# A change to a kernel

A Trainium2 kernel in Tile for eight cores. Each change is traced through the code before it is run; then its result is given, and at the end why.

## The inputs

From the reference program:

~~~python
kernel_name = 'mk_prb_d1_jaxref_r4_53ed4b'
~~~

The reference program's inputs, by name, type and shape, before any split over the cores:

~~~text
L0_attn_x: bfloat16 [4, 2048, 256]
L0_attn_w_in: bfloat16 [768, 256]
L0_attn_b_in: bfloat16 [768]
L0_attn_w_out: bfloat16 [256, 256]
L0_attn_b_out: bfloat16 [256]
L0_ffn_router_w: bfloat16 [32, 256]
L0_ffn_router_b: bfloat16 [32]
L0_ffn_weights1: bfloat16 [32, 256, 64]
L0_ffn_bias1: bfloat16 [32, 64]
L0_ffn_weights2: bfloat16 [32, 64, 256]
L0_ffn_bias2: bfloat16 [32, 256]
~~~

## The kernel

This version passes the check below.

~~~python
import numpy as np
from concourse import mybir, bass
from concourse.libnrt import get_dma_mask_from_physical, PhysicalAddress, logical_to_physical_core_id
BF = mybir.dt.bfloat16
F16 = mybir.dt.float16
F32 = mybir.dt.float32
U16 = mybir.dt.uint16
I32 = mybir.dt.int32
ET = mybir.EngineType
OP = mybir.AluOpType
AF = mybir.ActivationFunctionType
AX = mybir.AxisListType
C = 48
E = 32
NS = E * C
NT = 1024
NEG = -1.0e9
BIG = 1.0e30
ENG = dict(zip("adg", ("xev01 xev00 xev10 xev11 ohtc0 xnev00 xnev01 ohtc1 idxd0 ve0 xnev11 ye0011 ye0000 ye0111 ye0100 ye0101 qe1 ye1000 ye1001 ye1010 ye1011 ye1111 ye1110 ye1100 mte0 ve1 ote0 ote1", "xn02 z0 xn01 xn03 xn00 sl0 cs0 xn12 xn13 xn10 sl1 xnev10 cs1 qe0 idxd1 ye0010 ye0001 ye0110 ye1101 poe mte1", "ta0 tb0 ta1 tb1 z1 dd0 oht0 oht1 dd1 xn11")))
ENG = {n: k for k, v in ENG.items() for n in v.split()}
STORES = "o02 o01 o03 r02 r01 r03 o11 o12 o13 r11 r12 o00 r13 o10 r00 r10"
ORDER = """
w4 bn00 bn01 bn03 wrt xtr01 bn02 wrc xtr00 xev01 gate sum w1 ag0 sumc xtr10 bn12 std0 xtr11 w3 bn11
xev00 bn10 bn13 xev10 ta0 lg0 rstd0 ag1 pw0 tb0 xev11 tu0 pw1 xn02 ta1 pwe01 z0 lg1 w4 std1 xn01 mx0
pwe00 tu1 tb1 pwe11 oh0 pwe02 xn03 z1 rank0 xn00 pwe10 ohtr0 dd0 rm0 ohtc0 xntr00 mx1 pwe12 oht0 rk0
xntr01 w1 oh1 xnev00 q480 rank1 oht1 kd0 xnev01 cn rstd1 idx0 dd1 sl0 cm bqp ca ohtr1 vm0 xn11 i160
ohtc1 flm kd1 rep0 cs0 qm0 xn12 idxd0 rm1 ve0 xn13 g00 rk1 km0 xn10 q481 xntr11 idx1 xnev11 ovf ke0
g01 xntr10 i161 sl1 f100 xnev10 cs1 qe0 rep1 f101 rl00 idxd1 g10 icm1 f2001 rl01 idxc1 f2000 ye0011
ye0010 icm0 f2011 ye0000 idxc0 km1 g11 ye0001 ye0111 ye0110 sm0 ke1 f2010 mx03 qm1 ye0100 mx01
ye0101 f110 qe1 mx02 c0 mx00 sm1 rl10 f2100 mx13 f111 ye1000 mx11 ye1001 f2101 mx10 rl11 fn02 fn01
ye1010 out02 f2111 ye1011 out01 fn03 ye1111 X02 f2110 out03 X01 mt0 ye1110 ye1101 ye1100 X03 fn00
vm1 mte0 out00 c1 po mx12 ve1 pm0 poe mt1 w2 ex00 ex03 mte1 ex02 fn11 pm1 out11 ex01 X11 pv00 pv01
ex10 fn12 fn13 out12 ex13 pv02 pv10 pv03 out13 fn10 w1 ex11 X12 orc0 X13 onm0 ex12 pv11 pv13 out10
ot0 pv12 w1 ote0 orc1 onm1 pr0 ot1 w2 pra0 ote1 X00 pr1 pra1 X10
"""
def input_shard_spec():
    return {"L0_attn_x": (("core_a", "core_b"), "hbm", None)}
def _bf16_bits(a):
    u = np.ascontiguousarray(a, dtype=np.float32).view(np.uint32)
    return ((u + 0x7FFF + ((u >> 16) & 1)) >> 16).astype(np.uint16)
def _f16_bits(a):
    return np.ascontiguousarray(a, dtype=np.float16).view(np.uint16)
def _consts():
    p = np.arange(128)[:, None]
    q = np.arange(128)[None, :]
    one = np.ones((128, 1))
    parts = [
        ("ident", _bf16_bits(p == q), BF),
        ("tri", _bf16_bits(p < q), BF),
        ("desc", _f16_bits(one * (32 - np.arange(32))[None, :]), F16),
        ("e48", _f16_bits(one * (48 * np.arange(32))[None, :]), F16),
        ("i48", _f16_bits(one * np.arange(48)[None, :]), F16),
        ("tok", _f16_bits(p + 128 * np.arange(4)[None, :]), F16),
        ("m16", _f16_bits(p % 16 == q % 16), F16),
        ("a8", _f16_bits(p // 16 == np.arange(8)[None, :]), F16),
        ("mask", _bf16_bits(np.where(q <= p % 32, 0.0, NEG)[:, 0:32]), BF),
        ("maskT", _bf16_bits(np.where(p % 32 <= q, 0.0, NEG)[:, 0:32]), BF),
        ("qcon", _bf16_bits(np.where(p == 0, 1.0, (p < 4) & (q // 32 < p))), BF),
        ("kcon", _bf16_bits(np.where(p % 32 == 16, 1.0, np.where((p % 32 > 16) & (p % 32 < 20) & (p % 32 - 16 == q // 32), NEG, 0.0))), BF),
    ]
    off, cols = {}, []
    n = 0
    for name, a, dt in parts:
        off[name] = (n, a.shape[1], dt)
        cols.append(a)
        n += a.shape[1]
    return np.concatenate(cols, axis=1), off
def kernel(tc, ins, outs):
    nc = tc.nc
    out = outs[0]
    x = ins["L0_attn_x"]
    xv = x[:, :, :].rearrange("a n c -> (a n) c").rearrange("(s p j) c -> s p j c", p=128, j=4)
    outv = out[:, :, :].rearrange("b (s p j) c -> (b s) p j c", p=128, j=4).rearrange("(q t) p j c -> q t p j c", t=2)
    carr, coff = _consts()
    cdram = nc.inline_tensor(carr, name="consts47")
    selq = _bf16_bits(np.arange(16)[:, None] == (np.arange(16 * C)[None, :] // C))
    sdram = nc.inline_tensor(selq, name="selq47")
    crow = np.arange(512)[None, :] % 32
    qrows = nc.inline_tensor(_bf16_bits(crow == 17 + np.arange(3)[:, None]), name="qrows47")
    TT = nc.vector.tensor_tensor
    with tc.sbuf_pool(name="sb", bufs=1) as pool, tc.psum_pool(name="ps", bufs=1) as pp:
        every = [[pool.tile([128, 7, 256], BF, name=f"every{s}{j}") for j in range(4)] for s in range(2)]
        xt = pool.tile([128, 2, 4, 256], BF, name="xt")
        res = pool.tile([128, 2, 4, 256], BF, name="res")
        nA = coff["mask"][0]
        cstA = pool.tile([128, nA], U16, name="cstA")
        cstB = pool.tile([128, carr.shape[1] - nA], U16, name="cstB")
        ones = pool.tile([128, 128], BF, name="ones")
        def K(name):
            o, n, dt = coff[name]
            return (cstA[:, o:o + n] if o < nA else cstB[:, o - nA:o - nA + n]).bitcast(dt)
        def bank(dt=F32, tag="m"):
            return pp.tile([128, 512 if dt is F32 else 1024], dt, tag=tag, name=tag, bufs=1 if tag == "w" else 7)
        ident = K("ident")
        wr = pool.tile([32, 256], BF, name="wr")
        rb = pool.tile([128, 32], BF, name="rb")
        win = pool.tile([128, 6, 256], BF, name="win")
        wout = pool.tile([128, 2, 256], BF, name="wout")
        w1 = pool.tile([128, 32, 128], BF, name="w1")
        w2 = pool.tile([128, 16, 256], BF, name="w2")
        b1 = pool.tile([16, 128], BF, name="b1")
        selb = pool.tile([16, 16 * C], U16, name="selb")
        b2b = pool.tile([128, 4, 256], BF, name="b2b")
        bin_ = pool.tile([128, 768], BF, name="bin")
        bo = pool.tile([128, 256], BF, name="bo")
        gate = pool.tile([128, 128], BF, name="gate")
        epst = pool.tile([128, 1], F32, name="epst")
        dum = pool.tile([128, 1], F32, name="dum")
        xT = pool.tile([128, 2, 2, 512], BF, name="xT")
        xn = pool.tile([128, 2, 4, 256], BF, name="xn")
        S2 = range(2)
        xnT = [pool.tile([128, 512, 2], BF, name=f"xnT{s}") for s in S2]
        xs = [[pool.tile([128, NS // 2, 2], BF, name=f"xs{s}{h}") for h in S2] for s in S2]
        ys = [pool.tile([128, NS + 4, 2], BF, name=f"ys{s}") for s in S2]
        yt = [pool.tile([128, 516, 2], BF, name=f"yt{s}") for s in S2]
        h = [pool.tile([128, 16, C], BF, name=f"h{s}") for s in S2]
        idxd = [pool.tile([128, NS // 16], U16, name=f"idxd{s}") for s in S2]
        idxc = [pool.tile([128, 33], U16, name=f"idxc{s}") for s in S2]
        ohT = [pool.tile([128, 128], BF, name=f"ohT{s}") for s in S2]
        mv = [pool.tile([128, 4, 2], F32, name=f"mv{s}") for s in S2]
        lnv = [pool.tile([128, 4], F32, name=f"lnv{s}") for s in S2]
        rstd = [pool.tile([128, 4], F32, name=f"rstd{s}") for s in S2]
        std = [pool.tile([128, 4], F32, name=f"std{s}") for s in S2]
        st = [pool.tile([128, 4, 6], F32, name=f"st{s}") for s in S2]
        ta = [pool.tile([128, 4, 32], F32, name=f"ta{s}") for s in S2]
        tb = [pool.tile([128, 4, 32], F32, name=f"tb{s}") for s in S2]
        z = [pool.tile([128, 4, 32], F32, name=f"z{s}") for s in S2]
        oha = pool.tile([128, 2, 4, 32], BF, name="oha")
        oh = [oha[:, s] for s in S2]
        cnt = pool.tile([128, 8], F32, name="cnt")
        xz = [pool.tile([128, 4, 32], F32, name=f"xz{s}") for s in S2]
        oht = [pool.tile([128, 4, 32], F16, name=f"oht{s}") for s in S2]
        q48 = [pool.tile([128, 4, 48], F16, name=f"q48{s}") for s in S2]
        i16s = [pool.tile([16, NS // 16], F16, name=f"i16s{s}") for s in S2]
        cs = [pool.tile([128, 4, 8], F16, name=f"cs{s}") for s in S2]
        mx = [pool.tile([128, 4], F32, name=f"mx{s}") for s in S2]
        kd = [pool.tile([128, 4], F32, name=f"kd{s}") for s in S2]
        rk = [pool.tile([128, 2, 4], F32, name=f"rk") ][0]
        si = [pool.tile([128, 4], F32, name=f"si{s}") for s in S2]
        flag = pool.tile([128, 1], I32, name="flag")
        wrT = pool.tile([128, 2, 32], BF, name="wrT")
        sb_ = pool.tile([128, 32], F32, name="sbc")
        wq = pool.tile([128, 2, 16, 32], BF, name="wq")
        wk = pool.tile([128, 2, 16, 32], BF, name="wk")
        wv = pool.tile([128, 2, 256], BF, name="wv")
        woT = pool.tile([128, 2, 256], BF, name="woT")
        bqp = pool.tile([128, 16, 32], BF, name="bqp")
        xa0 = pool.tile([128, 2, 256], F32, name="xa0")
        qT = [pool.tile([128, 4, 128], BF, name=f"qT{s}") for s in S2]
        kT = [pool.tile([128, 4, 128], BF, name=f"kT{s}") for s in S2]
        va = [pool.tile([128, 16, 17], BF, name=f"va{s}") for s in S2]
        nm = [pool.tile([128, 4, 128], BF, name=f"nm{s}") for s in S2]
        qm = [pool.tile([128, 4, 128], BF, name=f"qm{s}") for s in S2]
        pe = [pool.tile([128, 16, 128], BF, name=f"pe{s}") for s in S2]
        rs = [pool.tile([128, 16], F32, name=f"rs{s}") for s in S2]
        ob = [pool.tile([128, 16, 16], BF, name=f"ob{s}") for s in S2]
        obT = [pool.tile([128, 2, 128], BF, name=f"obT{s}") for s in S2]
        def loads():
            w1v = w1[:].rearrange("p e (k h) -> p e k h", k=2)
            w1d_ = ins["L0_ffn_weights1"][:, :, :].rearrange("e (p k) h -> p e k h", k=2)
            w2d_ = ins["L0_ffn_weights2"][:, :, :].rearrange("(q r) h c -> (r h) q c", r=2)
            nc.sync.dma_start(out=xt[:, 0, 0:2], in_=xv[0][:, 0:2])
            nc.sync.dma_start(out=xt[:, 0, 2:4], in_=xv[0][:, 2:4])
            nc.vector.memset(bqp[:].bitcast(F32), 0.0)
            nc.vector.memset(bin_[:].bitcast(F32)[:, 256:384], 0.0)
            nc.scalar.dma_start(out=cstA[:], in_=cdram[:, 0:nA])
            nc.scalar.dma_start(out=wr[:], in_=ins["L0_ffn_router_w"][:, :])
            nc.scalar.dma_start(out=rb[:], in_=ins["L0_ffn_router_b"][:].partition_broadcast(128))
            nc.sync.dma_start(out=xt[:, 1], in_=xv[1])
            nc.sync.dma_start(out=cstB[:], in_=cdram[:, nA:])
            nc.sync.dma_start(out=bqp[1:4].bitcast(U16), in_=qrows[:, :].rearrange("r (h d) -> r h d", d=32))
            nc.sync.dma_start(out=bin_[0:1, :], in_=ins["L0_attn_b_in"][:].unsqueeze(0))
            nc.gpsimd.memset(epst[:], 1e-5)
            nc.gpsimd.memset(ones[:], 1.0)
            nc.scalar.preload_act_table_set("natural_log_exp_and_others")
            nc.scalar.dma_start(out=win[:], in_=ins["L0_attn_w_in"][:, :].rearrange("(i p) c -> p i c", p=128))
            nc.sync.dma_start(out=w1v[:, 0:16], in_=w1d_[:, 0:16])
            nc.gpsimd.dma_start(out=b1[:], in_=ins["L0_ffn_bias1"][:, :].rearrange("(q r) h -> q (r h)", r=2))
            nc.gpsimd.dma_start(out=selb[:], in_=sdram[:, :])
            nc.gpsimd.memset(bo[:].bitcast(F32), 0.0)
            nc.gpsimd.dma_start(out=bo[0:1, :], in_=ins["L0_attn_b_out"][:].unsqueeze(0))
            nc.gpsimd.memset(b2b[:].bitcast(F32), 0.0)
            nc.sync.dma_start(out=w2[:, 0:8], in_=w2d_[:, 0:8])
            nc.sync.dma_start(out=w1v[:, 16:32], in_=w1d_[:, 16:32])
            nc.sync.dma_start(out=w2[:, 8:16], in_=w2d_[:, 8:16])
            for j in range(4):
                nc.sync.dma_start(out=b2b[32 * j:32 * j + 32, j, :], in_=ins["L0_ffn_bias2"][:, :])
            nc.sync.dma_start(out=wout[:], in_=ins["L0_attn_w_out"][:, :].rearrange("(i p) c -> p i c", p=128))
        def memsets():
            f = lambda ap: nc.gpsimd.memset(ap, 0.0)
            f(wq[:].bitcast(F32)[:, :, :, 8:16])
            f(wk[:].bitcast(F32)[:, :, :, 8:16])
            for s in S2:
                nc.gpsimd.memset(idxc[s][:, 32:33], 0)
                f(nm[s][:].bitcast(F32))
                f(ys[s][:].bitcast(F32)[:, NS:NS + 4, 0])
                nc.gpsimd.memset(va[s][:, :, 16:17], 1.0)
        sh = [128, 4, 32]
        b3 = lambda a: a.unsqueeze(2).broadcast_to(sh)
        b2_ = lambda a: a.unsqueeze(1).broadcast_to(sh)
        ops = {}
        B = {}
        def V(n):
            return nc.gpsimd if ENG.get(n) == "g" else nc.vector
        def copy(n, out, in_):
            if ENG.get(n) == "d":
                nc.vector.tensor_copy(out, in_)
            else:
                nc.scalar.copy(out, in_)
        def op(name):
            def put(f):
                ops[name] = f
                return f
            return put
        def tr4(key, src):
            B[key] = bank(BF)
            for j in range(4):
                nc.tensor.transpose(B[key][:, 128 * j:128 * j + 128], src(j), ident)
        @op("wrt")
        def _():
            B["wr"] = bank(BF)
            for k in S2:
                nc.tensor.transpose(B["wr"][:, 32 * k:32 * k + 32], wr[:, k::2], ident[0:32, 0:32])
        @op("wrc")
        def _():
            nc.scalar.copy(wrT[:], B["wr"][:, 0:64].rearrange("p (k e) -> p k e", k=2))
        @op("sum")
        def _():
            B["sum"] = bank()
            for k in S2:
                nc.tensor.matmul(B["sum"][:, 0:32], lhsT=ones[:], rhs=wrT[:, k, :], start=(k == 0), stop=(k == 1))
        @op("sumc")
        def _():
            nc.scalar.copy(sb_[:], B["sum"][:, 0:32])
        def bn(s, j):
            nc.vector.bn_stats(out=st[s][:, j, :], in_=xt[:, s, j, :])
        def ag(s):
            for j in range(4):
                nc.vector.bn_aggr(out=mv[s][:, j, :], in_=st[s][:, j, :])
        def stds(s):
            nc.scalar.activation(lnv[s][:], mv[s][:, :, 1], AF.Ln, bias=epst[:])
            nc.scalar.activation(std[s][:], lnv[s][:], AF.Exp, scale=0.5)
        def r_rstd(s):
            nc.vector.reciprocal(rstd[s][:], std[s][:])
        lg = {}
        def logits(s):
            lg[s] = bank()
            for j in range(4):
                for k in S2:
                    nc.tensor.matmul(lg[s][:, 32 * j:32 * j + 32], lhsT=xT[:, k, s, 128 * j:128 * j + 128], rhs=wrT[:, k, :], start=(k == 0), stop=(k == 1))
        def r_ta(s):
            V(f"ta{s}").tensor_tensor(out=ta[s][:], in0=b2_(sb_[:]), in1=b3(mv[s][:, :, 0]), op=OP.mult)
        def r_tb(s):
            V(f"tb{s}").tensor_tensor(out=tb[s][:], in0=b2_(rb[:]), in1=b3(std[s][:]), op=OP.mult)
        def r_tu(s):
            TT(out=ta[s][:], in0=lg[s][:, 0:128].rearrange("p (j e) -> p j e", j=4), in1=ta[s][:], op=OP.subtract)
        def r_z(s):
            V(f"z{s}").tensor_tensor(out=z[s][:], in0=ta[s][:], in1=tb[s][:], op=OP.add)
        def r_mx(s):
            nc.vector.tensor_reduce(out=mx[s][:], in_=z[s][:], axis=AX.X, op=OP.max)
        def r_oh(s):
            TT(out=oh[s], in0=z[s][:], in1=b3(mx[s][:]), op=OP.is_equal)
        def r_oht(s):
            V(f"oht{s}").tensor_tensor(out=oht[s][:], in0=oh[s], in1=b3(K("tok")), op=OP.mult)
        rp = {}
        def rank_mm(s):
            rp[s] = bank()
            nc.tensor.matmul(rp[s][:, 0:128], lhsT=K("tri"), rhs=oh[s].rearrange("p j e -> p (j e)"), start=True, stop=False)
            for j in range(3):
                nc.tensor.matmul(rp[s][:, 32 * (j + 1):128], lhsT=ones[:], rhs=oh[s][:, j:j + 1, :].broadcast_to([128, 3 - j, 32]), start=False, stop=(j == 2))
        def r_rm(s):
            TT(out=xz[s][:], in0=oh[s], in1=rp[s][:, 0:128].rearrange("p (j e) -> p j e", j=4), op=OP.mult)
        def r_rk(s):
            nc.vector.tensor_reduce(out=rk[:, s, :], in_=xz[s][:], axis=AX.X, op=OP.add)
        def r_dd(s):
            V(f"dd{s}").tensor_tensor(out=ta[s][:], in0=oh[s], in1=b2_(K("e48")), op=OP.mult)
        def r_kd(s):
            nc.vector.tensor_reduce(out=kd[s][:], in_=ta[s][:], axis=AX.X, op=OP.add)
        def r_slot(s):
            V(f"sl{s}").tensor_tensor(out=si[s][:], in0=rk[:, s, :], in1=kd[s][:], op=OP.add)
        def r_q48(s):
            TT(out=q48[s][:], in0=K("i48").unsqueeze(1).broadcast_to([128, 4, 48]), in1=rk[:, s, :].unsqueeze(2).broadcast_to([128, 4, 48]), op=OP.is_equal)
        ip, p1 = {}, {}
        def idx_mm(s):
            p1[s] = bank()
            for r in range(3):
                for j in range(4):
                    nc.tensor.matmul(p1[s][0:16, 32 * r:32 * r + 32], lhsT=q48[s][:, j, 16 * r:16 * r + 16], rhs=oht[s][:, j, :], start=(j == 0), stop=(j == 3))
        def r_i16(s):
            nc.vector.tensor_scalar(out=i16s[s][:], in0=p1[s][0:16, 0:NS // 16], scalar1=511.0, scalar2=None, op0=OP.min)
        def rep_mm(s):
            ip[s] = bank()
            nc.tensor.matmul(ip[s][:, 0:NS // 16], lhsT=K("m16")[0:16, :], rhs=i16s[s][:], start=True, stop=True)
        def r_idx(s):
            copy(f"idxd{s}", idxd[s][:].rearrange("p (e r) -> p r e", r=3), ip[s][:, 0:NS // 16].rearrange("p (r e) -> p r e", r=3))
        def gather(s, hf):
            h2 = NS // 2
            nc.gpsimd.indirect_copy(xs[s][hf][:].bitcast(F32)[:, :, 0], xnT[s][:].bitcast(F32)[:, :, 0], idxd[s][:, h2 // 16 * hf:h2 // 16 * (hf + 1)], i_know_this_is_slow=True)
        def r_cs(s):
            V(f"cs{s}").tensor_tensor(out=cs[s][:], in0=K("a8").unsqueeze(1).broadcast_to([128, 4, 8]), in1=si[s][:].unsqueeze(2).broadcast_to([128, 4, 8]), op=OP.mult)
        ipc = {}
        def idxc_mm(s):
            ipc[s] = bank()
            nc.tensor.matmul(ipc[s][:, 0:32], lhsT=K("m16"), rhs=cs[s][:].rearrange("p j a -> p (j a)"), start=True, stop=True)
        def r_idxc(s):
            nc.vector.tensor_scalar(out=idxc[s][:, 0:32], in0=ipc[s][:, 0:32], scalar1=float(NS - 1), scalar2=0.0, op0=OP.min, op1=OP.max)
        def oh_tr(s):
            B["oh", s] = bank(BF)
            nc.tensor.transpose(B["oh", s][:, 0:128], oh[s].rearrange("p j e -> p (j e)"), ident)
        def oh_tc(s):
            copy(f"ohtc{s}", ohT[s][:], B["oh", s][:, 0:128])
        def r_xn(s, j):
            V(f"xn{s}{j}").tensor_scalar(out=xn[:, s, j, :], in0=xt[:, s, j, :], scalar1=mv[s][:, j, 0:1], scalar2=rstd[s][:, j:j + 1], op0=OP.subtract, op1=OP.mult)
        def f1(s, b):
            hp = B["h", s, b] = bank()
            nc.tensor.matmul(hp[:, 0:8 * C], lhsT=b1[:], rhs=selb[:, 8 * C * b:8 * C * b + 8 * C].bitcast(BF), start=True, stop=False)
            for o in range(8):
                for k in S2:
                    for par in S2:
                        e = 16 * b + 2 * o + par
                        nc.tensor.matmul(hp[64 * par:64 * par + 64, o * C:o * C + C], lhsT=w1[:, e, 64 * k:64 * k + 64], rhs=xs[s][b][:, (2 * o + par) * C:(2 * o + par) * C + C, k], start=False, stop=(o == 7 and k == 1))
        def relu(s, b):
            nc.scalar.activation(h[s][:, 8 * b:8 * b + 8, :], B["h", s, b][:, 0:8 * C].rearrange("p (a c) -> p a c", c=C), AF.Relu)
        def f2(s, b, hf):
            yp = B["y", s, b, hf] = [bank(), bank()]
            for o in range(8):
                for par in S2:
                    nc.tensor.matmul(yp[par][:, o * C:o * C + C], lhsT=w2[64 * par:64 * par + 64, 8 * b + o, 128 * hf:128 * hf + 128], rhs=h[s][64 * par:64 * par + 64, 8 * b + o, :], start=True, stop=True)
        def yev(s, b, hf, par):
            dst = ys[s][:, 0:NS, :].rearrange("p (q r c) f -> p q r c f", r=2, c=C)[:, 8 * b:8 * b + 8, par, :, hf]
            src = B["y", s, b, hf][par][:, 0:8 * C].rearrange("p (a c) -> p a c", c=C)
            copy(f"ye{s}{b}{hf}{par}", dst, src)
        def combine(s):
            nc.gpsimd.indirect_copy(yt[s][:].bitcast(F32)[:, :, 0], ys[s][:].bitcast(F32)[:, :, 0], idxc[s][:], i_know_this_is_slow=True)
        def fin(s, j):
            f = B["f", s, j] = bank()
            nc.tensor.matmul(f[:, 0:256], lhsT=ohT[s][:], rhs=b2b[:, j, :], start=True, stop=False)
            for hf in S2:
                nc.tensor.matmul(f[:, 128 * hf:128 * hf + 128], lhsT=yt[s][:, 128 * j:128 * j + 128, hf], rhs=gate[:], start=False, stop=(hf == 1))
        def out_(s, j):
            nc.vector.scalar_tensor_tensor(out=xa0[:, s, :] if j == 0 else res[:, s, j, :], in0=B["f", s, j][:, 0:256], scalar=0.0, in1=xt[:, s, j, :], op0=OP.max, op1=OP.add)
        @op("cn")
        def _():
            B["fl"] = bank()
            for j in range(4):
                nc.tensor.matmul(B["fl"][:, 0:64], lhsT=ones[:], rhs=oha[:, :, j, :], start=(j == 0), stop=(j == 3))
        @op("cm")
        def _():
            nc.vector.tensor_reduce(out=cnt[:, 0:1], in_=B["fl"][:, 0:64], axis=AX.X, op=OP.max)
        @op("ca")
        def _():
            nc.vector.tensor_reduce(out=cnt[:, 1:2], in_=B["fl"][:, 0:64], axis=AX.X, op=OP.add)
        @op("flm")
        def _():
            nc.vector.scalar_tensor_tensor(out=flag[:], in0=cnt[:, 0:1], scalar=float(C) + 0.5, in1=cnt[:, 1:2], op0=OP.is_ge, op1=OP.add)
        ohv = [pool.tile([128, 4, 32], BF, name=f"ohv{s}") for s in S2]
        nohT = [pool.tile([32, 512], BF, name=f"nohT{s}") for s in S2]
        w1d = pool.tile([128, 2, 128], BF, name="w1d")
        w2d = pool.tile([128, 256], BF, name="w2d")
        ohTd = pool.tile([128, 128], BF, name="ohTd")
        sel1 = pool.tile([16, 1], BF, name="sel1")
        sel2 = pool.tile([32, 2], BF, name="sel2")
        hd = pool.tile([128, 512], BF, name="hd")
        def overflow():
            val = nc.values_load(flag[0:1, 0:1], skip_runtime_bounds_check_because="it is only compared with zero")
            with tc.If(val > NT, preferred_fallthrough_block=True):
                nc.vector.memset(gate[:], 0.0)
                pt, hp = bank(BF), bank()
                yf = [bank(), bank()]
                for s in S2:
                    TT(out=ta[s][:], in0=z[s][:], in1=b3(mx[s][:]), op=OP.is_equal)
                    TT(out=ta[s][:], in0=ta[s][:], in1=b2_(K("desc")), op=OP.mult)
                    nc.vector.tensor_reduce(out=kd[s][:], in_=ta[s][:], axis=AX.X, op=OP.max)
                    TT(out=ohv[s][:], in0=b2_(K("desc")), in1=b3(kd[s][:]), op=OP.is_equal)
                    nc.tensor.transpose(pt[:, 0:128], ohv[s][:].rearrange("p j e -> p (j e)"), ident)
                    nc.vector.tensor_copy(ohTd[:], pt[:, 0:128])
                    nc.vector.memset(ohT[s][:], 0.0)
                    for j in range(4):
                        nc.tensor.transpose(pt[0:32, 128 * j:128 * j + 128], ohv[s][:, j, :], ident)
                    nc.vector.tensor_scalar(out=nohT[s][:], in0=pt[0:32, 0:512], scalar1=1.0, scalar2=BIG, op0=OP.subtract, op1=OP.mult)
                    for j in range(4):
                        nc.tensor.matmul(yf[j // 2][:, 256 * (j % 2):256 * (j % 2) + 256], lhsT=ohTd[:], rhs=b2b[:, j, :], start=(j % 2 == 0), stop=False)
                    with tc.For_i(0, 16, 1) as q:
                        nc.vector.tensor_copy(w1d[:], w1[:, bass.ds(2 * q, 2), :])
                        nc.vector.tensor_copy(w2d[:], w2[:, bass.ds(q, 1), :].rearrange("p a c -> p (a c)"))
                        nc.vector.tensor_copy(sel1[:], ident[0:16, bass.ds(q, 1)])
                        nc.vector.tensor_copy(sel2[:], ident[0:32, bass.ds(2 * q, 2)])
                        nc.tensor.matmul(hp[:], lhsT=b1[:], rhs=sel1[:].broadcast_to([16, 512]), start=True, stop=False)
                        for par in S2:
                            for k in S2:
                                nc.tensor.matmul(hp[64 * par:64 * par + 64, :], lhsT=w1d[:, par, 64 * k:64 * k + 64], rhs=xnT[s][:, :, k], start=False, stop=False)
                        for par in S2:
                            nc.tensor.matmul(hp[64 * par:64 * par + 64, :], lhsT=sel2[:, par:par + 1].broadcast_to([32, 64]), rhs=nohT[s][:], start=False, stop=True)
                        nc.scalar.activation(hd[:], hp[:], AF.Relu)
                        for j in range(4):
                            nc.tensor.matmul(yf[j // 2][:, 256 * (j % 2):256 * (j % 2) + 256], lhsT=hd[:, 128 * j:128 * j + 128], rhs=w2d[:], start=False, stop=False)
                    for j in range(4):
                        nc.tensor.matmul(yf[j // 2][:, 256 * (j % 2):256 * (j % 2) + 256], lhsT=gate[:], rhs=w2d[:], start=False, stop=True)
                        nc.vector.scalar_tensor_tensor(out=xt[:, s, j, :], in0=yf[j // 2][:, 256 * (j % 2):256 * (j % 2) + 256], scalar=0.0, in1=xt[:, s, j, :], op0=OP.max, op1=OP.add)
        wt = pp.tile([128, 512], F32, tag="w", name="w", bufs=1)
        def warm(n):
            for _ in range(n):
                nc.tensor.matmul(wt[:], lhsT=ones[:], rhs=ones[:].unsqueeze(1).broadcast_to([128, 4, 128]), start=True, stop=True)
        @op("bqp")
        def _():
            nc.scalar.mul(bqp[0:1, :, 0:16], bin_[0:1, 0:256].rearrange("p (h d) -> p h d", d=16), 0.25)
        def pw(k):
            pb = B["pw", k] = bank(BF)
            for i in range(6):
                nc.tensor.transpose(pb[:, 128 * i:128 * i + 128], win[:, i, k::2], ident)
        def pwe(k, i):
            src = B["pw", k][:, 256 * i:256 * i + 256]
            if i == 2:
                nc.scalar.copy(wv[:, k, :], src)
            else:
                src = src.rearrange("p (h d) -> p h d", d=16)
                if i == 0:
                    nc.scalar.mul(wq[:, k, :, 0:16], src, 0.25)
                else:
                    nc.scalar.copy(wk[:, k, :, 0:16], src)
        @op("po")
        def _():
            pb = B["po"] = bank(BF)
            for k in S2:
                for i in S2:
                    nc.tensor.transpose(pb[:, 256 * k + 128 * i:256 * k + 128 * i + 128], wout[:, i, 128 * k:128 * k + 128], ident)
        @op("poe")
        def _():
            copy("poe", woT[:], B["po"][:, 0:512].rearrange("p (k o) -> p k o", k=2))
        grp = lambda w, k, t: w[:, k, 4 * t:4 * t + 4, :].rearrange("p a b -> p (a b)")
        def q_mm(s):
            pq = B["q", s] = bank()
            for t in range(4):
                o = slice(128 * t, 128 * t + 128)
                nc.tensor.matmul(pq[:, o], lhsT=bqp[:, 4 * t:4 * t + 4, :].rearrange("p a b -> p (a b)"), rhs=K("qcon"), start=True, stop=False)
                for k in S2:
                    nc.tensor.matmul(pq[:, o], lhsT=grp(wq, k, t), rhs=xnT[s][:, 0:128, k], start=False, stop=(k == 1))
        def q_ev(s):
            copy(f"qe{s}", qT[s][:], B["q", s][:].rearrange("p (t q) -> p t q", t=4))
        def k_mm(s):
            pk = B["k", s] = bank()
            for t in range(4):
                for k in S2:
                    nc.tensor.matmul(pk[:, 128 * t:128 * t + 128], lhsT=grp(wk, k, t), rhs=xnT[s][:, 0:128, k], start=(k == 0), stop=(k == 1))
        def k_ev(s):
            TT(out=kT[s][:], in0=B["k", s][:].rearrange("p (t q) -> p t q", t=4), in1=K("kcon").unsqueeze(1).broadcast_to([128, 4, 128]), op=OP.add)
        def v_mm(s):
            pv = B["v", s] = bank()
            nc.tensor.matmul(pv[:, 0:256], lhsT=ones[:], rhs=bin_[:, 512:768], start=True, stop=False)
            for k in S2:
                nc.tensor.matmul(pv[:, 0:256], lhsT=xnT[s][:, 0:128, k], rhs=wv[:, k, :], start=False, stop=(k == 1))
        def v_ev(s):
            copy(f"ve{s}", va[s][:, :, 0:16], B["v", s][:, 0:256].rearrange("p (h d) -> p h d", d=16))
        def qk(key, s, l, r, m):
            gs = range(4)
            for g in gs:
                B[key, s, g] = bank()
            for t in range(4):
                for g in gs:
                    nc.tensor.matmul(B[key, s, g][:, 128 * t:128 * t + 128], lhsT=l[s][32 * g:32 * g + 32, t, :], rhs=r[s][32 * g:32 * g + 32, t, :], start=(t == 0), stop=False)
            for g in gs:
                for b in range(4):
                    q = slice(32 * b, 32 * b + 32)
                    nc.tensor.matmul(B[key, s, g][q, :].rearrange("p (t q) -> p t q", t=4)[:, :, q], lhsT=ident[q, q], rhs=K(m)[q, :].unsqueeze(1).broadcast_to([32, 4, 32]), start=False, stop=True, tile_position=(32 * b, 32 * b))
        def smax_mm(s):
            qk("s", s, qT, kT, "mask")
        def smax(s, g):
            nc.vector.tensor_reduce(out=nm[s][:, :, 32 * g + 16], in_=B["s", s, g][:].rearrange("p (t q) -> p t q", t=4), axis=AX.X, op=OP.max, negate=True)
        def mt_mm(s):
            B["mt", s] = bank()
            nc.tensor.matmul(B["mt", s][:], lhsT=ident, rhs=qT[s][:].rearrange("p t q -> p (t q)"), start=True, stop=False)
            for t in range(4):
                nc.tensor.matmul(B["mt", s][:, 128 * t:128 * t + 128], lhsT=nm[s][:, t, :], rhs=ident, start=False, stop=(t == 3))
        def mt_ev(s):
            copy(f"mte{s}", qm[s][:], B["mt", s][:].rearrange("p (t q) -> p t q", t=4))
        def p_mm(s):
            qk("p", s, kT, qm, "maskT")
        def p_exp(s, g):
            nc.scalar.activation(pe[s][:, 4 * g:4 * g + 4, :], B["p", s, g][:].rearrange("p (t q) -> p t q", t=4), AF.Exp)
        def pv_mm(s, g):
            if ("o", s) not in B:
                B["o", s] = bank()
            for t in range(4):
                hd_ = 4 * t + g
                nc.tensor.matmul(B["o", s][:, 17 * hd_:17 * hd_ + 17], lhsT=pe[s][:, 4 * g + t, :], rhs=va[s][:, hd_, :], start=True, stop=True)
        def o_rec(s):
            nc.vector.reciprocal(rs[s][:], B["o", s][:, 0:272].rearrange("p (h d) -> p h d", d=17)[:, :, 16])
        def o_nrm(s):
            TT(out=ob[s][:], in0=B["o", s][:, 0:272].rearrange("p (h d) -> p h d", d=17)[:, :, 0:16], in1=rs[s][:].unsqueeze(2).broadcast_to([128, 16, 16]), op=OP.mult)
        def ot_mm(s):
            pb = B["ot", s] = bank(BF)
            for k in S2:
                nc.tensor.transpose(pb[:, 128 * k:128 * k + 128], ob[s][:, 8 * k:8 * k + 8, :].rearrange("p h d -> p (h d)"), ident)
        def ot_ev(s):
            copy(f"ote{s}", obT[s][:], B["ot", s][:, 0:256].rearrange("p (k q) -> p k q", k=2))
        def pr_mm(s):
            po = B["pr", s] = bank()
            nc.tensor.matmul(po[:, 0:256], lhsT=ones[:], rhs=bo[:], start=True, stop=False)
            for k in S2:
                nc.tensor.matmul(po[:, 0:256], lhsT=obT[s][:, k, :], rhs=woT[:, k, :], start=False, stop=(k == 1))
        def pr_add(s):
            TT(out=res[:, s, 0, :], in0=B["pr", s][:, 0:256], in1=xa0[:, s, :], op=OP.add)
        first = []
        def phys(arm, rank):
            r0 = arm.logical - arm.logical % 8
            return PhysicalAddress.from_phys(logical_to_physical_core_id(r0 + rank, arm.node_id_4), node_id=arm.node_id_4)
        def send(cc, s, j):
            i = 4 * s + j
            first.append(i)
            for arm in tc.SwitchCoreId([ET.Pool], n=128):
                r = arm.logical % 8
                if r != 0:
                    tgt = phys(arm, 0)
                    mask = get_dma_mask_from_physical(arm.pa.phys, tgt.phys)
                    cc.remote_dma(every[s][j][:, r - 1, :], res[:, s, j, :], remote_sem=cc.sems[i], pid=tgt.pnc, routing_id=tgt.rid, dma_engine_mask=mask, local_sem=cc.sems[8])
                    if len(first) == 8:
                        cc.wait_inc(cc.sems[8], 8 * bin(mask).count("1"), acquire_for_writing=[res[:]], block_collective=True)
                elif len(first) == 1:
                    cc.wait_entry_barrier(synchronizes=[t[:] for e in every for t in e])
        def stores(cc):
            for arm in tc.SwitchCoreId([ET.Pool, ET.SP], n=128):
                if arm.logical % 8 != 0:
                    continue
                tot = sum(bin(get_dma_mask_from_physical(phys(arm, q).phys, arm.pa.phys)).count("1") for q in range(1, 8))
                for n in STORES.split():
                    s, j = int(n[1]), int(n[2])
                    if n[0] == "o":
                        nc.sync.dma_start(out=outv[0, s, :, j, :], in_=res[:, s, j, :])
                    else:
                        cc.wait_inc(cc.sems[4 * s + j], tot, acquire=[every[s][j][:]])
                        nc.sync.dma_start(out=outv[1:8, s, :, j, :].rearrange("q p c -> p q c"), in_=every[s][j][:])
        P = lambda f, *a: (lambda: f(*a))
        for s in S2:
            for k in S2:
                ops[f"xtr{s}{k}"] = P(tr4, ("x", s, k), lambda j, s=s, k=k: xt[:, s, j, k::2])
                ops[f"xev{s}{k}"] = lambda s=s, k=k: copy(f"xev{s}{k}", xT[:, k, s, :], B["x", s, k][:, 0:512])
                ops[f"xntr{s}{k}"] = P(tr4, ("xn", s, k), lambda j, s=s, k=k: xn[:, s, j, k::2])
                ops[f"xnev{s}{k}"] = lambda s=s, k=k: copy(f"xnev{s}{k}", xnT[s][:, :, k], B["xn", s, k][:, 0:512])
                ops[f"g{s}{k}"] = P(gather, s, k)
                ops[f"f1{s}{k}"] = P(f1, s, k)
                ops[f"rl{s}{k}"] = P(relu, s, k)
                for hf in S2:
                    ops[f"f2{s}{k}{hf}"] = P(f2, s, k, hf)
                    for par in S2:
                        ops[f"ye{s}{k}{hf}{par}"] = P(yev, s, k, hf, par)
            for j in range(4):
                ops[f"bn{s}{j}"] = P(bn, s, j)
                ops[f"xn{s}{j}"] = P(r_xn, s, j)
                ops[f"fn{s}{j}"] = P(fin, s, j)
                ops[f"out{s}{j}"] = P(out_, s, j)
                ops[f"mx{s}{j}"] = P(smax, s, j)
                ops[f"ex{s}{j}"] = P(p_exp, s, j)
                ops[f"pv{s}{j}"] = P(pv_mm, s, j)
            for n, f in dict(ag=ag, std=stds, rstd=r_rstd, lg=logits, ta=r_ta, tb=r_tb, tu=r_tu, z=r_z, mx=r_mx, oh=r_oh, dd=r_dd, kd=r_kd, sl=r_slot, oht=r_oht, rank=rank_mm, rm=r_rm, rk=r_rk, q48=r_q48, idx=idx_mm, i16=r_i16, rep=rep_mm, idxd=r_idx, cs=r_cs, icm=idxc_mm, idxc=r_idxc, ohtr=oh_tr, ohtc=oh_tc, c=combine, qm=q_mm, qe=q_ev, km=k_mm, sm=smax_mm, pm=p_mm, ke=k_ev, vm=v_mm, ve=v_ev, mt=mt_mm, mte=mt_ev, orc=o_rec, onm=o_nrm, ot=ot_mm, ote=ot_ev, pr=pr_mm, pra=pr_add).items():
                ops[f"{n}{s}"] = P(f, s)
            ops[f"pw{s}"] = P(pw, s)
            for i in range(3):
                ops[f"pwe{s}{i}"] = P(pwe, s, i)
        ops["gate"] = lambda: nc.vector.tensor_copy(gate[:], ident)
        ops["ovf"] = overflow
        for n in range(1, 9):
            ops[f"w{n}"] = P(warm, n)
        loads()
        memsets()
        with tc.collective(replica_groups=[list(range(8))], shared_outs=[t[:] for e in every for t in e], sems=9) as cc:
            for s in S2:
                for j in range(4):
                    ops[f"X{s}{j}"] = P(send, cc, s, j)
            with tc.manual_schedule(engines={ET.PE, ET.Activation, ET.DVE, ET.Pool}):
                for name in ORDER.split():
                    ops[name]()
            stores(cc)
~~~

## The check

Each version is built for the chip and then run in the instruction-level simulator with its race detector on. The run must end, and the outputs must be finite and agree with the reference within bounds. A version can fail by a data race, a semaphore race, a deadlock, NaN or inf, wrong values, a read of memory that it has not written, or a refusal by the build. The simulator fills memory that was never written with NaN and refuses most reads of bytes that still belong to an earlier tile. Tile gives a tile its slot at its first write; tiles of one tag take their slots in the order in which the code first writes them, while other ready work may be reordered; a deadlock over slots is found when the kernel is built.

## Change 1, to the kernel above

~~~diff
--- before.py
+++ after.py
@@ -24,14 +24,14 @@
 xev00 bn10 bn13 xev10 ta0 lg0 rstd0 ag1 pw0 tb0 xev11 tu0 pw1 xn02 ta1 pwe01 z0 lg1 w4 std1 xn01 mx0
 pwe00 tu1 tb1 pwe11 oh0 pwe02 xn03 z1 rank0 xn00 pwe10 ohtr0 dd0 rm0 ohtc0 xntr00 mx1 pwe12 oht0 rk0
 xntr01 w1 oh1 xnev00 q480 rank1 oht1 kd0 xnev01 cn rstd1 idx0 dd1 sl0 cm bqp ca ohtr1 vm0 xn11 i160
-ohtc1 flm kd1 rep0 cs0 qm0 xn12 idxd0 rm1 ve0 xn13 g00 rk1 km0 xn10 q481 xntr11 idx1 xnev11 ovf ke0
-g01 xntr10 i161 sl1 f100 xnev10 cs1 qe0 rep1 f101 rl00 idxd1 g10 icm1 f2001 rl01 idxc1 f2000 ye0011
-ye0010 icm0 f2011 ye0000 idxc0 km1 g11 ye0001 ye0111 ye0110 sm0 ke1 f2010 mx03 qm1 ye0100 mx01
-ye0101 f110 qe1 mx02 c0 mx00 sm1 rl10 f2100 mx13 f111 ye1000 mx11 ye1001 f2101 mx10 rl11 fn02 fn01
-ye1010 out02 f2111 ye1011 out01 fn03 ye1111 X02 f2110 out03 X01 mt0 ye1110 ye1101 ye1100 X03 fn00
-vm1 mte0 out00 c1 po mx12 ve1 pm0 poe mt1 w2 ex00 ex03 mte1 ex02 fn11 pm1 out11 ex01 X11 pv00 pv01
-ex10 fn12 fn13 out12 ex13 pv02 pv10 pv03 out13 fn10 w1 ex11 X12 orc0 X13 onm0 ex12 pv11 pv13 out10
-ot0 pv12 w1 ote0 orc1 onm1 pr0 ot1 w2 pra0 ote1 X00 pr1 pra1 X10
+ohtc1 flm kd1 rep0 cs0 qm0 xn12 idxd0 rm1 ve0 xn13 g00 rk1 km0 xn10 q481 xntr10 xntr11 idx1 xnev11
+xnev10 ovf ke0 g01 i161 sl1 f100 cs1 qe0 rep1 f101 rl00 idxd1 g10 icm1 f2001 rl01 idxc1 f2000 ye0011
+ye0010 icm0 f2011 ye0000 idxc0 km1 g11 ye0001 ye0111 ye0110 sm0 ke1 f2010 mx03 qm1 ye0100 mx01 ye0101
+f110 qe1 mx02 c0 mx00 sm1 rl10 f2100 mx13 f111 ye1000 mx11 ye1001 f2101 mx10 rl11 fn02 fn01 ye1010 out02
+f2111 ye1011 out01 fn03 ye1111 X02 f2110 out03 X01 mt0 ye1110 ye1101 ye1100 X03 fn00 vm1 mte0 out00 c1
+po mx12 ve1 pm0 poe mt1 w2 ex00 ex03 mte1 ex02 fn11 pm1 out11 ex01 X11 pv00 pv01 ex10 fn12 fn13 out12
+ex13 pv02 pv10 pv03 out13 fn10 w1 ex11 X12 orc0 X13 onm0 ex12 pv11 pv13 out10 ot0 pv12 w1 ote0 orc1 onm1
+pr0 ot1 w2 pra0 ote1 X00 pr1 pra1 X10
 """
 def input_shard_spec():
     return {"L0_attn_x": (("core_a", "core_b"), "hbm", None)}
@@ -352,7 +352,7 @@
             nc.vector.tensor_reduce(out=cnt[:, 1:2], in_=B["fl"][:, 0:64], axis=AX.X, op=OP.add)
         @op("flm")
         def _():
-            nc.vector.scalar_tensor_tensor(out=flag[:], in0=cnt[:, 0:1], scalar=float(C) + 0.5, in1=cnt[:, 1:2], op0=OP.is_ge, op1=OP.add)
+            nc.vector.scalar_tensor_tensor(out=flag[:], in0=cnt[:, 0:1], scalar=8.5, in1=cnt[:, 1:2], op0=OP.is_ge, op1=OP.add)
         ohv = [pool.tile([128, 4, 32], BF, name=f"ohv{s}") for s in S2]
         nohT = [pool.tile([32, 512], BF, name=f"nohT{s}") for s in S2]
         w1d = pool.tile([128, 2, 128], BF, name="w1d")
@@ -395,7 +395,8 @@
                         for j in range(4):
                             nc.tensor.matmul(yf[j // 2][:, 256 * (j % 2):256 * (j % 2) + 256], lhsT=hd[:, 128 * j:128 * j + 128], rhs=w2d[:], start=False, stop=False)
                     for j in range(4):
-                        nc.tensor.matmul(yf[j // 2][:, 256 * (j % 2):256 * (j % 2) + 256], lhsT=gate[:], rhs=w2d[:], start=False, stop=True)
+                        nc.tensor.matmul(yf[j // 2][:, 256 * (j % 2):256 * (j % 2) + 256], lhsT=gate[:], rhs=w2d[:], start=False, stop=(j % 2 == 1))
+                    for j in range(4):
                         nc.vector.scalar_tensor_tensor(out=xt[:, s, j, :], in0=yf[j // 2][:, 256 * (j % 2):256 * (j % 2) + 256], scalar=0.0, in1=xt[:, s, j, :], op0=OP.max, op1=OP.add)
         wt = pp.tile([128, 512], F32, tag="w", name="w", bufs=1)
         def warm(n):
~~~

### Trace

1. The diff, hunk by hunk.
 - ORDER: `xntr10` moves ahead of `xntr11`, and `xnev10` moves from after `i161 sl1 f100` to just before `ovf`. The remaining lines are rewrapped. This touches one bank of tag "m" and `xnT[1][:, :, 0]`.
 - `flm`: the scalar goes from 48.5 to 8.5. This touches `flag` and so the branch taken in `overflow`.
 - `overflow`, last part: the closing `gate` matmuls now run for all four j before any `scalar_tensor_tensor`, with `stop=(j % 2 == 1)`. This touches banks `yf[0]` and `yf[1]`.

2. What does 8.5 do? `cn` counts tokens per (s, e) over 64 columns. Each s has 512 tokens over 32 experts, so the mean is 16 and the maximum is at least 16. `is_ge` gives 1. `ca` sums the counts to 1024, so `flag` is at least 1025, and `tc.If(val > NT)` is taken on every core. The overflow body, skipped whenever no expert count reached 49, now always produces the FFN result. It has to be followed in full.

3. Is everything the body reads written by then? It reads `xnT[s][:, :, k]` for both s and k. `xnev00` and `xnev01` stand well before `ovf`. The new order has `xntr10 xntr11 idx1 xnev11 xnev10 ovf`, so both halves of `xnT[1]` are written; with the old position `xnT[1][:, :, 0]` would have been unwritten. `xntr10` needs `xn[:, 1, 0..3]`: `xn11`, `xn12`, `xn13` and `xn10` all precede it. `z`, `mx`, `b1`, `w1`, `w2` and `b2b` have earlier writers.

4. Do the PSUM slots suffice? At `xntr10` the unread earlier banks are `q0` (read by `qe0`, after `ovf`) and `k0` (read by `ke0`, after `ovf`). Adding xn10, xn11 and `p1[1]` makes 5 of 7. `xnev11` and `xnev10` free two before `ovf`, leaving `q0`, `k0` and `p1[1]`. The body needs `pt`, `hp`, `yf[0]`, `yf[1]`, so 3 + 4 = 7 of 7. This is tight, but no eighth tile is wanted before one is released.

5. Does a fixed rotation of slots spoil this? In the passing order `yf[1]` would be seven tiles after `q0`, whose reader comes after `ovf`. That version builds, so slots are drawn from whatever is free, and the count in step 4 is the relevant one.

6. One-hot part, s=0. `ta` = (z == max), times `desc` 32..1. The reduce gives the first winner's desc, and `ohv` marks it. `pt[:, 0:128]` becomes [(j e), token], copied to `ohTd`. The four transposes then rewrite `pt[0:32, 0:512]`, ordered after that copy by the tile dependency. `nohT` = (1-1)·1e30 = 0 for the chosen expert and -1e30 otherwise, finite in bf16.

7. Accumulation in `yf`. j=0 has `start=True` on a whole bank; j=1 has `start=False` on columns 256:512, whose bits j=0 just cleared. The Trainium skill's PSUM page states that a matmul without the first flag overwrites where the bit is clear, so both halves begin with the bias. j=2 and j=3 do the same in `yf[1]`. `b2b[:, j]` is non-zero only in rows 32j to 32j+31, so the bias belongs to the right j.

8. Loop trips. q=0: `sel1` is column 0 of the identity, so `hp` = bias rows of experts 0 and 1 over 512 columns, with start over all four quadrants. Four K=128 matmuls add w1 for par 0 and 1 and k 0 and 1; channel 2p+k matches `xn[:, s, j, k::2]`. `sel2` columns 0 and 1 add `nohT` rows 0 and 1, so unchosen tokens go to about -1e30 and Relu gives 0. q=7 takes experts 14 and 15, `ds(14,2)`. q=15 takes 30 and 31, `ds(30,2)` within 32 columns. Every trip restarts `hp` with `start=True`, so no -1e30 carries over. `w2d` rows are (r h) of pair q, matching `hd`. No index leaves its tensor.

9. The closing hunk. `gate` is zero and `w2d` holds finite q=15 weights, so zeros are added to each half. Is j=0 left open by `stop=False`? The skill says the last flag has no observable effect, and j=1 closes the same bank. `fin` likewise gives stop only to `hf == 1` and reads columns 0:256. All reads now follow the closing matmuls, so no write enters a bank after its group was closed and read. PE write versus DVE read of one bank is a tracked tile dependency.

10. Second pass, s=1. `pt`, `hp`, `yf`, `ohTd` and `hd` are reused. j=0 and j=2 restart `yf` after the DVE reads of s=0, which Tile orders. `nohT` and `ohv` are per s.

11. Does the body spoil later code? `kd[1]` is overwritten with 1..32, and `sl1` comes after `ovf`, so `si[1]` is wrong. `r_idxc` clamps it to 0..1535, and `ys` is fully written before `c1`, so the gather returns finite, wrongly chosen values. `fin` multiplies them by `gate` = 0 and adds `ohT` = 0, so f = 0. `ohtc1` precedes `ovf` and cannot restore `ohT`. `out_` then gives max(0,0) + `xt`, where `xt` already holds relu(FFN) + x. The FFN is counted exactly once.

12. Does the changed `xt` leak? `bn`, `xtr` and `xn` for both s are before `ovf`; afterwards only `out_` reads `xt`. Attention uses `xnT`, unchanged. The cost is one extra bf16 rounding of the residual for j=0, of order 2^-9 relative.

13. Run-time control flow. No remote send precedes `ovf`, and each core branches alone, so no core waits on another inside the body. The loop's barrier and semaphore resets are generated by Tile; their instructions are not printed.

14. Weighing. The riskiest new access is the body's read of `xnT[1][:, :, 0]`, closed by `xnev11 xnev10 ovf`. Next is the clobbered `kd[1]`, closed by the clamp and the zero `gate`. The slot count is exactly 7. The forecast is a pass, with residual doubt about a loop and branch body now executed on every core.

Verdict before the run: it passes the check (chance of passing: 77 in 100).

### Result

The version passed the check.

## Why change 1 passed

A near version read memory that it had not written, or went out of bounds:

~~~text
concourse.bass_interp.WorkerFailure: Worker process crashed during simulation: 1 (exit code 1), 2 (exit code 1), 3 (exit code 1), 4 (exit code 1), 5 (exit code 1), 6 (exit code 1), 7 (exit code 1), 8 (exit code 1)
Worker 1 raised RuntimeError: Attempt to read data for sbuf tensor xnT1_130 (id: 35) accessed memory that's uninitialized
(The other workers' errors are in this exception's `raised`, and on stderr.)
~~~

From that version to this one:

~~~diff
--- before.py
+++ after.py
@@ -25,12 +25,12 @@
 pwe00 tu1 tb1 pwe11 oh0 pwe02 xn03 z1 rank0 xn00 pwe10 ohtr0 dd0 rm0 ohtc0 xntr00 mx1 pwe12 oht0 rk0
 xntr01 w1 oh1 xnev00 q480 rank1 oht1 kd0 xnev01 cn rstd1 idx0 dd1 sl0 cm bqp ca ohtr1 vm0 xn11 i160
-ohtc1 flm kd1 rep0 cs0 qm0 xn12 idxd0 rm1 ve0 xn13 g00 rk1 km0 xn10 q481 xntr11 idx1 xnev11 ovf ke0
-g01 xntr10 i161 sl1 f100 xnev10 cs1 qe0 rep1 f101 rl00 idxd1 g10 icm1 f2001 rl01 idxc1 f2000 ye0011
-ye0010 icm0 f2011 ye0000 idxc0 km1 g11 ye0001 ye0111 ye0110 sm0 ke1 f2010 mx03 qm1 ye0100 mx01
-ye0101 f110 qe1 mx02 c0 mx00 sm1 rl10 f2100 mx13 f111 ye1000 mx11 ye1001 f2101 mx10 rl11 fn02 fn01
-ye1010 out02 f2111 ye1011 out01 fn03 ye1111 X02 f2110 out03 X01 mt0 ye1110 ye1101 ye1100 X03 fn00
-vm1 mte0 out00 c1 po mx12 ve1 pm0 poe mt1 w2 ex00 ex03 mte1 ex02 fn11 pm1 out11 ex01 X11 pv00 pv01
-ex10 fn12 fn13 out12 ex13 pv02 pv10 pv03 out13 fn10 w1 ex11 X12 orc0 X13 onm0 ex12 pv11 pv13 out10
-ot0 pv12 w1 ote0 orc1 onm1 pr0 ot1 w2 pra0 ote1 X00 pr1 pra1 X10
+ohtc1 flm kd1 rep0 cs0 qm0 xn12 idxd0 rm1 ve0 xn13 g00 rk1 km0 xn10 q481 xntr10 xntr11 idx1 xnev11
+xnev10 ovf ke0 g01 i161 sl1 f100 cs1 qe0 rep1 f101 rl00 idxd1 g10 icm1 f2001 rl01 idxc1 f2000 ye0011
+ye0010 icm0 f2011 ye0000 idxc0 km1 g11 ye0001 ye0111 ye0110 sm0 ke1 f2010 mx03 qm1 ye0100 mx01 ye0101
+f110 qe1 mx02 c0 mx00 sm1 rl10 f2100 mx13 f111 ye1000 mx11 ye1001 f2101 mx10 rl11 fn02 fn01 ye1010 out02
+f2111 ye1011 out01 fn03 ye1111 X02 f2110 out03 X01 mt0 ye1110 ye1101 ye1100 X03 fn00 vm1 mte0 out00 c1
+po mx12 ve1 pm0 poe mt1 w2 ex00 ex03 mte1 ex02 fn11 pm1 out11 ex01 X11 pv00 pv01 ex10 fn12 fn13 out12
+ex13 pv02 pv10 pv03 out13 fn10 w1 ex11 X12 orc0 X13 onm0 ex12 pv11 pv13 out10 ot0 pv12 w1 ote0 orc1 onm1
+pr0 ot1 w2 pra0 ote1 X00 pr1 pra1 X10
 """
 def input_shard_spec():
~~~

The riskiest access is the expert loop's `rhs=xnT[s][:, :, k]`. It reads both interleaved halves of both `xnT` tiles. With 8.5 in `flm`, the 1024 tokens guarantee some count of at least 16, so `flag` exceeds `NT` and the body always runs.

`xnT[1][:, :, 0]` has one writer, `xnev10`. This version issues `xntr10 xntr11 idx1 xnev11 xnev10 ovf`, so that half is written before the body. The near version had `xnev11 ovf` first, with `xntr10` and `xnev10` later. Its message names `xnT1_130` as uninitialized. It does not name the instruction; likely it is that matmul with s=1, k=0. Only ORDER differs between the two. The rule, that such a read of unwritten memory is refused, comes from the message and the check. The move also fits the seven "m" banks: three live (`q0`, `k0`, `p1[1]`) plus four for the body.

The old late `xnev10` also stands in the passing kernel. There 48.5 protected it, since the branch stays untaken while no count reaches 49 and no token's maximum is tied between experts.

After the branch, zeroed `gate` and `ohT` make `fin` give 0, and `out_` adds that to an `xt` that already holds the FFN. The clamp in `r_idxc` keeps the spoiled slots in range.

The trace in hindsight. Step 3 decided it: it named the half that the old position would leave unwritten, and the near run reports exactly that tensor. Steps 4, 9 and 11 close other real risks. Step 2's aside that the body was "skipped whenever no expert count reached 49" is too wide: `r_oh` marks every tied maximum, so a tie would lift the sum from `ca` above 1024 and take the branch too. With 8.5 the branch is taken either way.

Step 5 is off in its count: "`yf[1]` would be seven tiles after `q0`". Slots go by first write, and after `q0` the first writes are `k0`, xn11, `p1[1]`, `pt`, `yf[0]`, `yf[1]`, `hp`. So `yf[1]` is sixth and `hp` seventh. The inference about free slots does not depend on which one it is.

The doubts about the loop and branch on every core, left in step 13 to unprinted generated code, and about the exactly full seven banks are settled for the build and the simulator. The chip is not run.

To carry over. When a threshold makes a formerly skipped branch run, list every buffer its body reads, half by half, and check that each writer is issued before the branch rather than merely somewhere in the order.
